# A change to a kernel

A Trainium2 kernel in raw Bass. Each change is traced through the code before it is run; then its result is given, and at the end why.

## The inputs

From the reference program:

~~~python
kernel_name = 'mk_seq_postln_d1_jaxref_r8_5696b8'
~~~

The reference program's inputs, by name, type and shape:

~~~text
L0_attn_x: float32 [8, 512, 128]
L0_attn_Wq: float32 [128, 128]
L0_attn_Wk: float32 [128, 128]
L0_attn_Wv: float32 [128, 128]
L0_attn_Wo: float32 [128, 128]
L0_ffn_gate_weight: float32 [8, 128]
L0_ffn_W1: float32 [8, 128, 512]
L0_ffn_b1: float32 [8, 512]
L0_ffn_W2: float32 [8, 512, 128]
L0_ffn_b2: float32 [8, 128]
L0_ffn_Ws1: float32 [128, 512]
L0_ffn_bs1: float32 [512]
L0_ffn_Ws2: float32 [512, 128]
L0_ffn_bs2: float32 [128]
~~~

## The kernel

This version passes the check below. Parts that the changes do not touch are left out, as marked.

~~~python
from contextlib import ExitStack
import concourse.bass as bass
from concourse import mybir
ALU = mybir.AluOpType
ACT = mybir.ActivationFunctionType
AX = mybir.AxisListType
F32 = mybir.dt.float32
F32R = mybir.dt.float32r
BF16 = mybir.dt.bfloat16
U32 = mybir.dt.uint32
I32 = mybir.dt.int32
DEBUG = False
P = 128
NB = 8
S = 512
D = 128
NH = 16
DK = 8
NG = 4
NC = S // P
NE = 8
NX = NE + 1
F = 512
NF = F // P
TOK = NB * S
NCH = TOK // P
TOPK = 2 * TOK
EPS = 1e-5
SCALE = DK ** -0.5
NEG = -1e30
SEG = {0: 0, 1: 512, 3: 896, 2: 1024}
SEGW = 1280
BSTEPS = [(0,), (1, 3), (2,)]
MAX_ORDER = (0, 3, 1, 2)
MROW = 3 * P // 4
SUM_AT, HI_AT, LO_AT = ((11, 0), (12, 0)), ((1, 1), (2, 0)), ((2, 1), (3, 0))
MISC_USERS = (
# ... lines 38 to 40 left out
MISC_AT = {name: at for name, _, at in MISC_USERS}
V_AT, AT_AT, WO_AT, XT_AT, LG_AT = (MISC_AT[k] for k in ("v", "at", "wo", "xt", "lg"))
OT_AT = (MISC_AT["ot0"], MISC_AT["ot1"])
PROJ_AT = tuple(MISC_AT[f"proj{w}"] for w in range(4))
M_AT = {MISC_AT[f"m{g}"]: g for g in range(NG)}
LATE = (("wo", D), ("gw", NE), ("ident", P), ("selo", 36), ("heads", 4), ("minus", 1), ("b1", NX * NF), ("b2", NX))
def has(t, lag):
    return not isinstance(t, int) or 0 <= t + lag < NB
def later(t, lag):
    return not isinstance(t, int) or t + lag > 0
def group_after(t, g, ahead):
    lag, g = divmod(g + ahead, NG)
    return (lag, g) if has(t, lag) else None
def maxima_of(t, s, k):
    if (which := group_after(t, s // 4, 2)) is None:
        return None
    lag, g = which
    jp, order = divmod(2 * (s % 4) + k, NC)
    return lag, g, jp, MAX_ORDER[order], 8 * g + 4 * jp + order
# ... lines 60 to 77 left out
def moe_layer(nc, xT, xr, early, late, w1, w2, sele, out, dbg=None):
    ctx = ExitStack()
    with ctx:
        def sb(name, shape, dt=F32):
            return ctx.enter_context(nc.sbuf_tensor(name, shape, dt))
        def sem(name):
            return ctx.enter_context(nc.semaphore(name))
        early_sb = sb("early_sb", [P, 5 * D + 2 * S])
        wproj = early_sb[:, 0:5 * D].rearrange("p (w d) -> p w d", w=5)
        cos_sb, sin_sb = early_sb[:, 5 * D:5 * D + S], early_sb[:, 5 * D + S:]
        late_sb = sb("late_sb", [P, sum(w for _, w in LATE)])
        wo_sb, gw_sb, id_sb, selo_sb, heads, minus, b1_sb, b2_sb = (
            late_sb[:, sum(w for _, w in LATE[:k]):sum(w for _, w in LATE[:k + 1])] for k in range(len(LATE)))
        sele_f = sb("sele_f", [NE, NE * P])
        x1 = sb("x1", [P, NCH, D])
        x1h = sb("x1h", [P, TOK], F32R)
        x1l = sb("x1l", [P, TOK], F32R)
        score = sb("score", [P, NCH, NE])
        loaded, loaded_late = sem("loaded"), sem("loaded_late")
        attention(nc, locals())
        experts(nc, locals())
def attention(nc, kept):
    (xT, xr, early, late, sele, early_sb, late_sb, sele_f, wproj, wo_sb, gw_sb, cos_sb, sin_sb, id_sb, selo_sb, heads, minus,
     x1, x1h, x1l, score, loaded, loaded_late, out, dbg) = (kept[k] for k in (
         "xT", "xr", "early", "late", "sele", "early_sb", "late_sb", "sele_f", "wproj", "wo_sb", "gw_sb", "cos_sb", "sin_sb",
         "id_sb", "selo_sb", "heads", "minus", "x1", "x1h", "x1l", "score", "loaded", "loaded_late", "out", "dbg"))
    ctx = ExitStack()
    with ctx:
        def sb(name, shape, dt=F32):
            return ctx.enter_context(nc.sbuf_tensor(name, shape, dt))
        def sem(name):
            return ctx.enter_context(nc.semaphore(name))
# ... lines 110 to 136 left out
        ps = ctx.enter_context(nc.psum_tensor("ps", [P, 8, 512], F32))
        MISC = 7
# ... lines 139 to 167 left out
        block = ctx.enter_context(nc.Block())
        def bodies(eng, body):
            for t in range(-2, 2):
                body(t)
            with eng.Fori(2, NB - 2) as t:
                body(t)
            for t in range(NB - 2, NB + 1):
                body(t)
        @block.sync
        def _(sp):
            sp.dma_start(early_sb[:], early).then_inc(loaded, 16)
            sp.dma_start(xq[:], xT[:, 0:S]).then_inc(xq_in, 16)
            sp.dma_start(late_sb[:], late).then_inc(loaded_late, 16)
            sp.dma_start(sele_f[:], sele).then_inc(loaded_late, 16)
            def after(signal, value):
                sp.wait_ge(signal, value)
                sp.sem_inc(sp_step, 1)
            def body(t):
                for g in range(NG):
                    if (which := group_after(t, g, 3)) is not None:
                        lag, to = which
                        if later(t, lag):
                            after(b_done, 48 * (t + lag - 1) + 12 * to + 12)
                        if later(t, lag) or to >= 2:
                            after(km_dve, 4 * (t + lag) + to - 1)
                            after(km_pool, 4 * (t + lag) + to - 1)
                            after(km_act, 8 * (t + lag) + 2 * to - 2)
                        elif to == 0:
                            after(stacks_ready, 1)
                        if to == 0:
                            after(rope_lo, 2 * (t + lag + 1))
                        rows = slice(32 * to, 32 * to + 32)
                        step = NG + to % 2 - to
                        for r, (first, apart) in enumerate(((1, 1), (0, 2), (1, 2))):
                            sp.dma_start(qk[32 * r:32 * r + 32, to:to + step + 1:step, :].bitcast(F32),
                                         den[rows, first:first + apart + 1:apart, :].bitcast(F32)).then_inc(fill[to], 16)
                    if g == 0 and has(t, 2) and later(t, 2):
                        after(proj_done, 4 * (t + 2))
                        sp.dma_start(xq[:], xT[:, bass.ds((t + 2) * S, S)]).then_inc(xq_in, 16)
                    if g == 0 and has(t, -1):
                        if later(t, -1):
                            after(r_done, t - 1)
                        sp.dma_start(xres[:], xr[bass.ds((t - 1) * S, S), :].rearrange("(c p) d -> p c d", p=P)).then_inc(xr_in, 16)
                    if g == 1 and has(t, 1):
                        if later(t, 1):
                            after(v_done, t + 1)
                        sp.dma_start(xv[:], xT[:, bass.ds((t + 1) * S, S)]).then_inc(xv_in, 16)
                if has(t, -1):
                    after(n_done, t)
                    sp.dma_start(x1[:, bass.ds((t - 1) * NC, NC), :], xn[:]).then_inc(x1_kept, 16)
            bodies(nc.sync, body)
            if DEBUG:
                sp.wait_ge(x1_kept, 128)
                sp.wait_ge(lg_fin, 8)
                sp.dma_start(out.rearrange("(c p) d -> p c d", p=P), x1[:]).then_inc(xr_in, 16)
                sp.dma_start(dbg, score[:]).then_inc(xr_in, 16)
                sp.wait_ge(xr_in, 160)
        @block.gpsimd
        def _(pool):
            pool.wait_ge(loaded_late, 32)
            nc.gpsimd.memset(idb[:], 0.0)
            nc.gpsimd.memset(maskb[:], 0.0)
            nc.gpsimd.memset(rmax2[:].bitcast(F32), 0.0)
            nc.gpsimd.memset(vaug[:], 0.0)
            nc.gpsimd.memset(qk[:, 0:NG, :].bitcast(F32), 0.0)
            pool.drain()
            nc.gpsimd.affine_select(out=idb[:], in_=idb[:], compare_op=ALU.not_equal, fill=1.0, base=0,
                                    pattern=[[-1, P]], channel_multiplier=1)
            nc.gpsimd.memset(vaug[:, :, :, 8:9], 1.0)
            nc.gpsimd.affine_select(out=maskb[:], in_=maskb[:], compare_op=ALU.is_ge, fill=NEG, base=0,
                                    pattern=[[-1, P]], channel_multiplier=1).then_inc(ready, 1)
            def place(t, at):
                s, k = at
                g, u = divmod(s, 4)
                if has(t, 0) and k == 1:
                    mask(t, s)
                if has(t, 2) and at in SUM_AT:
                    n, w = t + 2, SUM_AT.index(at)
                    pool.wait_ge(rope_mul, 4 * n + 2 * w + 2)
                    nc.gpsimd.tensor_tensor(rsum[:, w, :], rot[:, 0, :], rot[:, 1, :], ALU.add).then_inc(rope_sum, 1)
                if has(t, 1) and at in LO_AT:
                    n, w = t + 1, LO_AT.index(at)
                    pool.wait_ge(rope_hi, 2 * n + w + 1)
                    nc.gpsimd.tensor_tensor(den[:, 3 * w, :], rsum[:, w, :], den[:, 1 + w, :].bitcast(F32),
                                            ALU.subtract).then_inc(rope_lo, 1)
                if u == 2 and k == 0 and (which := group_after(t, g, 3)) is not None:
                    lag, to = which
                    pool.wait_ge(fill[to], 48 * (t + lag + 1))
                    nc.gpsimd.tensor_tensor(km[:, to, 2, :], qk[:, NG + to % 2, :].bitcast(F32),
                                            heads[:, 2:3].to_broadcast([P, S]), ALU.mult).then_inc(km_pool, 1)
                if u == 1 and k == 0 and (which := group_after(t, g, 3)) is not None and later(t, which[0]):
                    lag, to = which
                    pool.wait_ge(b_done, 48 * (t + lag - 1) + 12 * to + 12)
                    pool.sem_inc(pool_step, 1)
                    pool.drain()
                    nc.gpsimd.memset(qk[MROW:P, to, :].bitcast(F32), 0.0).then_inc(zeroed, 1)
                    pool.drain()
                if has(t, -1) and at == (XT_AT[0] + 1, 0):
                    pool.wait_ge(xt_out, 2 * t)
                    nc.gpsimd.tensor_tensor(x1l[:, bass.ds((t - 1) * S, S)], x1T[:],
                                            x1h[:, bass.ds((t - 1) * S, S)].bitcast(F32), ALU.subtract).then_inc(x1l_done, 1)
            def mask(t, s):
                pool.wait_ge(b_exp, 48 * t + 3 * s + 3)
                pool.sem_inc(pool_step, 1)
                for i, next_i in ((0, 1), (3, 2)):
                    first, apart = SEG[i], SEG[next_i] - SEG[i]
                    blk = pexp[:, s // 4 % 2, s % 4, first:first + 2 * apart].rearrange("p (b n) -> p b n", b=2)[:, :, 0:P]
                    nc.gpsimd.affine_select(out=blk, in_=blk, compare_op=ALU.is_ge, fill=0.0, base=0,
                                            pattern=[[0, 2], [1, P]], channel_multiplier=-1).then_inc(p_masked, 1)
            def body(t):
                for s in range(16):
                    for k in range(2):
                        place(t, (s, k))
            bodies(nc.gpsimd, body)
# ... lines 282 to 494 left out
        def _(dve):
            dve.wait_ge(loaded, 16)
            dve.wait_ge(ready, 1)
            dve.wait_ge(loaded_late, 32)
            nc.vector.tensor_copy(idr[:], id_sb)
            nc.vector.tensor_copy(qk[:, NG:, :].rearrange("p g n -> p (g n)"), minus.to_broadcast([P, 2 * S]))\
              .then_inc(stacks_ready, 1)
            def maxima(t, s, k):
                if (step := maxima_of(t, s, k)) is None:
                    return
                lag, g, jp, i, number = step
                dve.wait_ge(a_done, 32 * (t + lag) + number + 1)
                bank = 2 * (number % 2)
                nc.vector.tensor_reduce(rmax[:, g % 2, i, 2 * jp:2 * jp + 2],
                                        ps[:, bank:bank + 2, 0:P * (i + 1)], AX.X, ALU.max).then_inc(a_max, 1)
            def split_maxima(t, g, ahead):
                if (which := group_after(t, g, ahead)) is None:
                    return
                lag, g = which
                dve.drain()
                if later(t, lag) or g > 0:
                    dve.wait_ge(m_tr, 4 * (t + lag) + g)
                nc.vector.tensor_copy(rmax2[:, :, MROW:MROW + 4], rmax[:, g % 2, :, :])
                dve.drain()
                nc.vector.tensor_tensor(rmax2[:, :, MROW + 4:MROW + 8], rmax[:, g % 2, :, :],
                                        rmax2[:, :, MROW:MROW + 4].bitcast(F32), ALU.subtract).then_inc(m_split, 1)
            def place(t, at):
                s, k = at
                if s % 4 == 2 and k == 0 and (which := group_after(t, s // 4, 3)) is not None:
# ... lines 524 to 526 left out
                    nc.vector.tensor_scalar(km[:, g, j, :], qk[:, NG + g % 2, :].bitcast(F32), heads[:, j:j + 1], None,
                                            ALU.mult).then_inc(km_dve, 1)
                if has(t, 2) and at in PROJ_AT:
                    n, w = t + 2, PROJ_AT.index(at)
# ... lines 531 to 567 left out
                if has(t, -1) and at == LG_AT:
# ... lines 569 to 572 left out
                    nc.vector.tensor_tensor(lg[:], logits, lsm[:, 0, :].unsqueeze(2).to_broadcast([P, NC, NE]),
                                            ALU.subtract).then_inc(lg_sub, 1)
                    dve.wait_ge(lg_exp, t)
                    nc.vector.tensor_reduce(lsm[:, 1, :], lg[:], AX.X, ALU.add)
# ... lines 577 to 580 left out
                    nc.vector.tensor_tensor(dst, lg[:], lsm[:, 0, :].unsqueeze(2).to_broadcast([P, NC, NE]),
                                            ALU.mult).then_inc(lg_fin, 1)
                    dve.drain()
            def body(t):
                for s in range(16):
                    if s % 4 == 0:
                        split_maxima(t, s // 4, 1)
                    for k in range(2):
                        maxima(t, s, k)
                        place(t, (s, k))
            bodies(nc.vector, body)
def experts(nc, kept):
    (w1, w2, sele_f, id_sb, b1_sb, b2_sb, x1, x1h, x1l, score, out) = (
        kept[k] for k in ("w1", "w2", "sele_f", "id_sb", "b1_sb", "b2_sb", "x1", "x1h", "x1l", "score", "out"))
    NT = TOK // S
    BITS = 30
    NS = NCH * NE
    ctx = ExitStack()
    with ctx:
        def sb(name, shape, dt=F32):
            return ctx.enter_context(nc.sbuf_tensor(name, shape, dt))
        def sem(name):
            return ctx.enter_context(nc.semaphore(name))
        ones = sb("ones", [P, P])
        before = sb("before", [P, P])
        ones_row = sb("ones_row", [P, NS])
        thr, trial, cand, need = (sb(n, [P, 1]) for n in ("thr", "trial", "cand", "need"))
        count = sb("count", [P, 1])
        hit = sb("hit", [P, NS])
        equal = sb("equal", [P, NE, NCH])
        rank = sb("rank", [P, NS])
        upto = sb("upto", [P, NS])
        gate = sb("gate", [P, NCH, NE])
        gT_hi = sb("gT_hi", [NE, TOK], F32R)
        gT_lo = sb("gT_lo", [NE, TOK], F32R)
        w_stage = sb("w_stage", [P, 2, F])
        b1_cur = sb("b1_cur", [P, 2, NF])
        sel_cur = sb("sel_cur", [NE, 2, P], F32R)
        w1h, w1l, w2h, w2l = (sb(n, [P, 2, F], F32R) for n in ("w1h", "w1l", "w2h", "w2l"))
        acc = sb("acc", [P, TOK])
        h = sb("h", [P, NF, S])
        hh = sb("hh", [P, 2, NF, S], F32R)
        hl = sb("hl", [P, 2, NF, S], F32R)
# ... lines 624 to 629 left out
        pe_ps = ctx.enter_context(nc.psum_tensor("pe_ps", [P, 8, 512], F32))
        built = sem("built")
        counted, totalled = sem("counted"), sem("totalled")
        eq_done, eq_sums, gate_done = sem("eq_done"), sem("eq_sums"), sem("gate_done")
        gt_tr, gt_hi, gt_lo = sem("gt_tr"), sem("gt_hi"), sem("gt_lo")
        w_in, w_split = sem("w_in"), sem("w_split")
        up_done, gelu_done = sem("up_done"), sem("gelu_done")
        hh_done, hl_done = sem("hh_done"), sem("hl_done")
        down_done, y_done = sem("down_done"), sem("y_done")
        g_done, g_out, acc_done = sem("g_done"), sem("g_out"), sem("acc_done")
        fin_tr, fin_in, fin_ready, stored = sem("fin_tr"), sem("fin_in"), sem("fin_ready"), sem("stored")
        sp_turn = sem("sp_turn")
        block = ctx.enter_context(nc.Block())
        def after(eng, signal, value):
            if not isinstance(value, int) or value > 0:
                eng.wait_ge(signal, value)
        def all_experts(eng, expert):
            expert(0, 0)
            expert(1, 1)
            with eng.Fori(0, (NE - 2) // 2) as i:
                expert(2 * i + 2, 0)
                expert(2 * i + 3, 1)
            expert(NE, 0)
        @block.sync
        def _(sp):
            def load(e):
                sp.dma_start(w_stage[:, 0, :], w1[:, bass.ds(e * F, F)]).then_inc(w_in, 16)
                sp.dma_start(w_stage[:, 1, :], w2[:, bass.ds(e * F, F)]).then_inc(w_in, 16)
            load(0)
            def expert(e, buf):
                if isinstance(e, int) and e == NE:
                    return
                sp.wait_ge(w_split, e + 1)
                sp.sem_inc(sp_turn, 1)
                load(e + 1)
            all_experts(nc.sync, expert)
            for c in range(8):
                sp.wait_ge(fin_ready, c + 1)
                sp.dma_start(out[c * S:(c + 1) * S, :].rearrange("(c p) d -> p c d", p=P), res2[:, NC * c:NC * c + NC, :])\
                  .then_inc(stored, 16)
            sp.wait_ge(stored, 16 * 8)
        @block.gpsimd
        def _(pool):
            nc.gpsimd.memset(ones[:], 1.0)
            nc.gpsimd.memset(ones_row[:], 1.0)
            nc.gpsimd.memset(before[:], 1.0)
            pool.drain()
            nc.gpsimd.affine_select(out=before[:], in_=before[:], compare_op=ALU.is_gt, fill=0.0, base=0,
                                    pattern=[[1, P]], channel_multiplier=-1).then_inc(built, 1)
            def expert(e, buf):
                if isinstance(e, int) and e == 0:
                    return
                for t in range(NT):
                    u = NT * e + t
                    pool.wait_ge(y_done, u + 1)
                    nc.gpsimd.tensor_tensor(acc[:, t * S:(t + 1) * S], acc[:, t * S:(t + 1) * S], part[:, t % 2, :],
                                            ALU.add).then_inc(acc_done, 1)
            all_experts(nc.gpsimd, expert)
        @block.scalar
        def _(act):
            for k in range(NT):
                act.wait_ge(gt_tr, k + 1)
                nc.scalar.activation(gT_hi[:, k * S:(k + 1) * S], pe_ps[0:NE, k, :], ACT.Copy).then_inc(gt_hi, 1)
            def expert(e, buf):
                for t in range(NT):
                    u = NT * e + t
                    for f in range(NF):
                        act.wait_ge(up_done, NF * u + f + 1)
                        after(act, hl_done, NF * (u - 1) + f + 1)
                        nc.scalar.activation(h[:, f, :], pe_ps[:, f, :], ACT.Gelu_apprx_tanh,
                                             bias=b1_cur[:, buf, f:f + 1]).then_inc(gelu_done, 1)
                    if not isinstance(e, int) or e > 0:
                        act.wait_ge(g_done, u - NT + 1)
                        act.wait_ge(y_done, u - 1)
                        nc.scalar.activation(gbc[:, t % 2, :], pe_ps[:, 6, :], ACT.Copy).then_inc(g_out, 1)
            all_experts(nc.scalar, expert)
        @block.tensor
        def _(pe):
            pe.wait_ge(built, 1)
            for k in range(BITS + 1):
                pe.wait_ge(counted, k + 1)
                nc.tensor.matmul(pe_ps[:, 7, 0:1], ones[:], count[:], start=True, stop=True).then_inc(totalled, 1)
            pe.wait_ge(eq_done, 1)
            nc.tensor.matmul(pe_ps[:, 5, 0:NS], ones[:], equal[:].rearrange("p e c -> p (e c)"), start=True, stop=True)
            nc.tensor.matmul(pe_ps[:, 6, 0:NS], before[:], equal[:].rearrange("p e c -> p (e c)"),
                             start=True, stop=True).then_inc(eq_sums, 1)
            pe.wait_ge(gate_done, 1)
            for k in range(NT):
                for c in range(NC):
                    last = nc.tensor.transpose(pe_ps[0:NE, k, P * c:P * (c + 1)], gate[:, NC * k + c, :], id_sb)
                last.then_inc(gt_tr, 1)
            pe.wait_ge(gt_lo, NT)
            def down(e, buf, t):
                u = NT * e + t
                after(pe, y_done, u - 1)
                n = 0
                for f in range(NF):
                    w = slice(P * f, P * (f + 1))
                    pe.wait_ge(hl_done, NF * u + f + 1)
                    for a, b in ((w2h, hh), (w2l, hh), (w2h, hl)):
                        last = nc.tensor.matmul(pe_ps[:, 4 + t % 2, :], a[:, buf, w], b[:, t % 2, f, :],
                                                start=(n == 0), stop=(n == 3 * NF - 1))
                        n += 1
                last.then_inc(down_done, 1)
            def final(t):
                pe.wait_ge(acc_done, NT * (NE - 1) + t + 1)
                after(pe, fin_in, t)
                for c in range(NC):
                    last = nc.tensor.transpose(pe_ps[:, 7, P * c:P * (c + 1)], acc[:, t * S + P * c:t * S + P * (c + 1)], id_sb)
                last.then_inc(fin_tr, 1)
            def expert(e, buf):
                pe.wait_ge(w_split, e + 1)
                for t in range(NT):
                    u = NT * e + t
                    for f in range(NF):
                        w = slice(P * f, P * (f + 1))
                        after(pe, gelu_done, NF * (u - 1) + f + 1)
                        xs = slice(t * S, (t + 1) * S)
                        for n, (a, b) in enumerate(((w1h, x1h), (w1l, x1h), (w1h, x1l))):
                            last = nc.tensor.matmul(pe_ps[:, f, :], a[:, buf, w], b[:, xs], start=(n == 0), stop=(n == 2))
                        last.then_inc(up_done, 1)
                    if not isinstance(e, int) or e > 0:
                        if not isinstance(e, int) or u > NT:
                            pe.wait_ge(g_out, u - NT)
                        nc.tensor.matmul(pe_ps[:, 6, :], sel_cur[:, buf, :], gT_hi[:, xs], start=True, stop=False)
                        nc.tensor.matmul(pe_ps[:, 6, :], sel_cur[:, buf, :], gT_lo[:, xs], start=False, stop=True)\
                          .then_inc(g_done, 1)
                    if t > 0:
                        down(e, buf, t - 1)
                    elif not isinstance(e, int) or e > 0:
                        down(e - 1, 1 - buf, NT - 1)
                    if isinstance(e, int) and e == NE and t >= 3:
                        final(t - 3)
            all_experts(nc.tensor, expert)
            down(NE, 0, NT - 1)
            for t in range(NT - 3, NT):
                final(t)
        @block.vector
        def _(dve):
            def split(e, buf):
                dve.wait_ge(w_in, 32 * (e + 1))
                for w, hi in ((0, w1h), (1, w2h)):
                    nc.vector.tensor_copy(hi[:, buf, :], w_stage[:, w, :])
                nc.vector.tensor_copy(b1_cur[:, buf, :], b1_sb[:, bass.ds(e * NF, NF)])
                if not isinstance(e, int) or e > 0:
                    nc.vector.tensor_copy(sel_cur[:, buf, :], sele_f[:, bass.ds((e - 1) * P, P)])
                dve.drain()
                for w, hi, lo in ((0, w1h, w1l), (1, w2h, w2l)):
                    last = nc.vector.tensor_tensor(lo[:, buf, :], w_stage[:, w, :], hi[:, buf, :].bitcast(F32), ALU.subtract)
                last.then_inc(w_split, 1)
            split(0, 0)
            dve.wait_ge(built, 1)
            flat = score[:].rearrange("p c e -> p (c e)")
            nc.vector.memset(thr[:].bitcast(U32), 0)
            dve.drain()
            for k in range(BITS):
                nc.vector.tensor_scalar(trial[:].bitcast(U32), thr[:].bitcast(U32), 1 << (BITS - 1 - k), None, ALU.bitwise_or)
                dve.drain()
                nc.vector.tensor_scalar(hit[:], flat, trial[:, 0:1], 0.0, ALU.is_ge, ALU.add, accum_out=count[:])\
                  .then_inc(counted, 1)
                dve.wait_ge(totalled, k + 1)
                nc.vector.scalar_tensor_tensor(cand[:], pe_ps[:, 7, 0:1], float(TOPK), trial[:], ALU.is_ge, ALU.mult)
                dve.drain()
                nc.vector.tensor_tensor(thr[:], thr[:], cand[:], ALU.max)
                dve.drain()
            nc.vector.tensor_scalar(hit[:], flat, thr[:, 0:1], 0.0, ALU.is_gt, ALU.add, accum_out=count[:]).then_inc(counted, 1)
            nc.vector.tensor_scalar(equal[:].rearrange("p e c -> p c e"), score[:], thr[:, 0:1], None, ALU.is_equal)\
              .then_inc(eq_done, 1)
            dve.wait_ge(totalled, BITS + 1)
            nc.vector.tensor_scalar(need[:], pe_ps[:, 7, 0:1], -1.0, float(TOPK), ALU.mult, ALU.add)
            dve.wait_ge(eq_sums, 1)
            nc.vector.tensor_tensor_scan(upto[:], ones_row[:], pe_ps[:, 5, 0:NS], 0.0, ALU.mult, ALU.add)
            dve.drain()
            nc.vector.tensor_tensor(upto[:], upto[:], pe_ps[:, 5, 0:NS], ALU.subtract)
            dve.drain()
            nc.vector.tensor_tensor(rank[:], upto[:], pe_ps[:, 6, 0:NS], ALU.add)
            dve.drain()
            nc.vector.scalar_tensor_tensor(upto[:], rank[:], need[:, 0:1], equal[:].rearrange("p e c -> p (e c)"),
                                           ALU.is_lt, ALU.mult)
            dve.drain()
            nc.vector.tensor_tensor(gate[:], hit[:].rearrange("p (c e) -> p c e", e=NE),
                                    upto[:].rearrange("p (e c) -> p c e", e=NE), ALU.add)
            dve.drain()
            nc.vector.tensor_tensor(gate[:], gate[:], score[:], ALU.mult).then_inc(gate_done, 1)
            for k in range(NT):
                dve.wait_ge(gt_hi, k + 1)
                nc.vector.tensor_tensor(gT_lo[:, k * S:(k + 1) * S], pe_ps[0:NE, k, :], gT_hi[:, k * S:(k + 1) * S].bitcast(F32),
                                        ALU.subtract).then_inc(gt_lo, 1)
            def gated(e, t):
                u = NT * e + t
                dve.wait_ge(down_done, u + 1)
                if isinstance(e, int) and e == 0:
                    nc.vector.tensor_scalar(acc[:, t * S:(t + 1) * S], pe_ps[:, 4 + t % 2, :], b2_sb[:, 0:1], None, ALU.add)\
                      .then_inc(y_done, 1)
                    return
                dve.wait_ge(g_out, u - NT + 1)
                after(dve, acc_done, u - NT - 1)
                nc.vector.scalar_tensor_tensor(part[:, t % 2, :], pe_ps[:, 4 + t % 2, :], b2_sb[:, bass.ds(e, 1)],
                                               gbc[:, t % 2, :], ALU.add, ALU.mult).then_inc(y_done, 1)
            def final(t):
                dve.wait_ge(fin_tr, t + 1)
                rows = res2[:, NC * t:NC * (t + 1), :].rearrange("p c d -> p (c d)")
                nc.vector.tensor_tensor(rows, pe_ps[:, 7, :], x1[:, NC * t:NC * (t + 1), :].rearrange("p c d -> p (c d)"),
                                        ALU.add).then_inc(fin_in, 1)
                dve.drain()
                for c in range(NC * t, NC * (t + 1)):
                    nc.vector.bn_stats(bst2[:, c, :], res2[:, c, :])
                dve.drain()
                for c in range(NC * t, NC * (t + 1)):
                    nc.vector.bn_aggr(bag2[:, c, :], bst2[:, c, :])
            def expert(e, buf):
                for t in range(NT):
                    u = NT * e + t
                    after(dve, down_done, u - 1)
                    for f in range(NF + 1):
                        if f < NF:
                            dve.wait_ge(gelu_done, NF * u + f + 1)
                            nc.vector.tensor_copy(hh[:, t % 2, f, :], h[:, f, :]).then_inc(hh_done, 1)
                        if f > 0:
                            dve.wait_ge(hh_done, NF * u + f)
                            nc.vector.tensor_tensor(hl[:, t % 2, f - 1, :], h[:, f - 1, :],
                                                    hh[:, t % 2, f - 1, :].bitcast(F32), ALU.subtract).then_inc(hl_done, 1)
                    if t > 0:
                        gated(e, t - 1)
                    elif not isinstance(e, int) or e > 0:
                        gated(e - 1, NT - 1)
                    if t == 3 and (not isinstance(e, int) or e < NE):
                        split(e + 1, 1 - buf)
                    if isinstance(e, int) and e == NE and t >= 3:
                        final(t - 3)
# ... lines 860 to 879 left out
def kernel(**inputs):
# ... lines 881 to 884 left out
    flat = x.reshape(TOK, D)
# ... lines 886 to 890 left out
    w1 = np.concatenate([f["Ws1"][None], f["W1"]], 0).transpose(1, 0, 2).reshape(D, NX * F)
    w2 = np.concatenate([f["Ws2"][None], f["W2"]], 0).reshape(NX, NF, P, D).transpose(2, 0, 1, 3).reshape(P, NX * F)
# ... lines 893 to 899 left out
    sele = np.zeros((NE, NE, P), np.float32)
    for e in range(NE):
        sele[e, e] = 1.0
    row = np.arange(P)
    wproj = np.concatenate([g["Wq"][dense].T, g["Wq"][other].T, g["Wk"][dense].T, g["Wk"][other].T, g["Wv"].T], 1)
    heads = (row[:, None] % 4 == np.arange(4)).astype(np.float32)
    minus = -((row >= MROW) & (row < MROW + 8)).astype(np.float32)[:, None]
# ... lines 907 to 909 left out
        xT=flat.T, xr=flat, early=np.concatenate([wproj, cos, sin], 1),
        late=np.concatenate([parts[name] for name, _ in LATE], 1), w1=w1, w2=w2, sele=sele.reshape(NE, NE * P),
# ... lines 912 to 914 left out
    aps = {k: nc.dram_tensor(k, v.shape, mybir.dt.from_np(v.dtype), kind="ExternalInput").ap() for k, v in arrays.items()}
    out = nc.dram_tensor("y", (TOK, D), F32, kind="ExternalOutput").ap()
    dbg = nc.dram_tensor("dbg", (P, NCH, NE), F32, kind="ExternalOutput").ap() if DEBUG else None
# ... lines 918 to 921 left out
~~~

## The check

Each version is built for the chip and then run in the instruction-level simulator with its race detector on. The run must end, and the outputs must be finite and agree with the reference within bounds. A version can fail by a data race, a semaphore race, a deadlock, NaN or inf, wrong values, a read of memory that it has not written, or a refusal by the build. The simulator fills memory that was never written with NaN and refuses most reads of bytes that still belong to an earlier tile.

## Change 1, to the kernel above

~~~diff
--- before.py
+++ after.py
@@ -88,18 +88,19 @@
         late_sb = sb("late_sb", [P, sum(w for _, w in LATE)])
         wo_sb, gw_sb, id_sb, selo_sb, heads, minus, b1_sb, b2_sb = (
             late_sb[:, sum(w for _, w in LATE[:k]):sum(w for _, w in LATE[:k + 1])] for k in range(len(LATE)))
-        sele_f = sb("sele_f", [NE, NE * P])
+        w_stage = sb("w_stage", [P, 2, F])
         x1 = sb("x1", [P, NCH, D])
         x1h = sb("x1h", [P, TOK], F32R)
         x1l = sb("x1l", [P, TOK], F32R)
         score = sb("score", [P, NCH, NE])
         loaded, loaded_late = sem("loaded"), sem("loaded_late")
+        w_in = sem("w_in")
         attention(nc, locals())
         experts(nc, locals())
 def attention(nc, kept):
-    (xT, xr, early, late, sele, early_sb, late_sb, sele_f, wproj, wo_sb, gw_sb, cos_sb, sin_sb, id_sb, selo_sb, heads, minus,
+    (xT, xr, early, late, early_sb, late_sb, w1, w2, w_stage, w_in, wproj, wo_sb, gw_sb, cos_sb, sin_sb, id_sb, selo_sb, heads, minus,
      x1, x1h, x1l, score, loaded, loaded_late, out, dbg) = (kept[k] for k in (
-         "xT", "xr", "early", "late", "sele", "early_sb", "late_sb", "sele_f", "wproj", "wo_sb", "gw_sb", "cos_sb", "sin_sb",
+         "xT", "xr", "early", "late", "early_sb", "late_sb", "w1", "w2", "w_stage", "w_in", "wproj", "wo_sb", "gw_sb", "cos_sb", "sin_sb",
          "id_sb", "selo_sb", "heads", "minus", "x1", "x1h", "x1l", "score", "loaded", "loaded_late", "out", "dbg"))
     ctx = ExitStack()
     with ctx:
@@ -178,7 +179,8 @@
             sp.dma_start(early_sb[:], early).then_inc(loaded, 16)
             sp.dma_start(xq[:], xT[:, 0:S]).then_inc(xq_in, 16)
             sp.dma_start(late_sb[:], late).then_inc(loaded_late, 16)
-            sp.dma_start(sele_f[:], sele).then_inc(loaded_late, 16)
+            sp.dma_start(w_stage[:, 0, :], w1[:, 0:F]).then_inc(w_in, 16)
+            sp.dma_start(w_stage[:, 1, :], w2[:, 0:F]).then_inc(w_in, 16)
             def after(signal, value):
                 sp.wait_ge(signal, value)
                 sp.sem_inc(sp_step, 1)
@@ -224,7 +226,7 @@
                 sp.wait_ge(xr_in, 160)
         @block.gpsimd
         def _(pool):
-            pool.wait_ge(loaded_late, 32)
+            pool.wait_ge(loaded_late, 16)
             nc.gpsimd.memset(idb[:], 0.0)
             nc.gpsimd.memset(maskb[:], 0.0)
             nc.gpsimd.memset(rmax2[:].bitcast(F32), 0.0)
@@ -495,7 +497,7 @@
         def _(dve):
             dve.wait_ge(loaded, 16)
             dve.wait_ge(ready, 1)
-            dve.wait_ge(loaded_late, 32)
+            dve.wait_ge(loaded_late, 16)
             nc.vector.tensor_copy(idr[:], id_sb)
             nc.vector.tensor_copy(qk[:, NG:, :].rearrange("p g n -> p (g n)"), minus.to_broadcast([P, 2 * S]))\
               .then_inc(stacks_ready, 1)
@@ -590,10 +592,11 @@
                         place(t, (s, k))
             bodies(nc.vector, body)
 def experts(nc, kept):
-    (w1, w2, sele_f, id_sb, b1_sb, b2_sb, x1, x1h, x1l, score, out) = (
-        kept[k] for k in ("w1", "w2", "sele_f", "id_sb", "b1_sb", "b2_sb", "x1", "x1h", "x1l", "score", "out"))
+    (w1, w2, sele, w_stage, w_in, id_sb, b1_sb, b2_sb, x1, x1h, x1l, score, out) = (
+        kept[k] for k in ("w1", "w2", "sele", "w_stage", "w_in", "id_sb", "b1_sb", "b2_sb", "x1", "x1h", "x1l", "score", "out"))
     NT = TOK // S
-    BITS = 30
+    ROUNDS = 15
+    TRIES = 4
     NS = NCH * NE
     ctx = ExitStack()
     with ctx:
@@ -604,8 +607,10 @@
         ones = sb("ones", [P, P])
         before = sb("before", [P, P])
         ones_row = sb("ones_row", [P, NS])
-        thr, trial, cand, need = (sb(n, [P, 1]) for n in ("thr", "trial", "cand", "need"))
-        count = sb("count", [P, 1])
+        sele_f = sb("sele_f", [NE, NE * P])
+        thr, need = sb("thr", [P, 1]), sb("need", [P, 1])
+        trial, cand, count = (sb(n, [P, TRIES]) for n in ("trial", "cand", "count"))
+        steps = sb("steps", [P, ROUNDS, TRIES])
         hit = sb("hit", [P, NS])
         equal = sb("equal", [P, NE, NCH])
         rank = sb("rank", [P, NS])
@@ -613,7 +618,6 @@
         gate = sb("gate", [P, NCH, NE])
         gT_hi = sb("gT_hi", [NE, TOK], F32R)
         gT_lo = sb("gT_lo", [NE, TOK], F32R)
-        w_stage = sb("w_stage", [P, 2, F])
         b1_cur = sb("b1_cur", [P, 2, NF])
         sel_cur = sb("sel_cur", [NE, 2, P], F32R)
         w1h, w1l, w2h, w2l = (sb(n, [P, 2, F], F32R) for n in ("w1h", "w1l", "w2h", "w2l"))
@@ -632,10 +636,12 @@
         counted, totalled = sem("counted"), sem("totalled")
         eq_done, eq_sums, gate_done = sem("eq_done"), sem("eq_sums"), sem("gate_done")
         gt_tr, gt_hi, gt_lo = sem("gt_tr"), sem("gt_hi"), sem("gt_lo")
-        w_in, w_split = sem("w_in"), sem("w_split")
+        w_split, sele_in = sem("w_split"), sem("sele_in")
         up_done, gelu_done = sem("up_done"), sem("gelu_done")
         hh_done, hl_done = sem("hh_done"), sem("hl_done")
+        hl_shared = sem("hl_shared")
         down_done, y_done = sem("down_done"), sem("y_done")
+        y_shared = sem("y_shared")
         g_done, g_out, acc_done = sem("g_done"), sem("g_out"), sem("acc_done")
         fin_tr, fin_in, fin_ready, stored = sem("fin_tr"), sem("fin_in"), sem("fin_ready"), sem("stored")
         sp_turn = sem("sp_turn")
@@ -643,6 +649,16 @@
         def after(eng, signal, value):
             if not isinstance(value, int) or value > 0:
                 eng.wait_ge(signal, value)
+        def hidden_split(eng, u, f):
+            if isinstance(u, int) and u < NT:
+                after(eng, hl_shared, NF * u + f + 1 if u >= 0 else 0)
+            else:
+                eng.wait_ge(hl_done, NF * (u - NT) + f + 1)
+        def output_read(eng, u):
+            if isinstance(u, int) and u < NT:
+                after(eng, y_shared, u + 1)
+            else:
+                eng.wait_ge(y_done, u - NT + 1)
         def all_experts(eng, expert):
             expert(0, 0)
             expert(1, 1)
@@ -655,7 +671,7 @@
             def load(e):
                 sp.dma_start(w_stage[:, 0, :], w1[:, bass.ds(e * F, F)]).then_inc(w_in, 16)
                 sp.dma_start(w_stage[:, 1, :], w2[:, bass.ds(e * F, F)]).then_inc(w_in, 16)
-            load(0)
+            sp.dma_start(sele_f[:], sele).then_inc(sele_in, 16)
             def expert(e, buf):
                 if isinstance(e, int) and e == NE:
                     return
@@ -677,55 +693,74 @@
             nc.gpsimd.affine_select(out=before[:], in_=before[:], compare_op=ALU.is_gt, fill=0.0, base=0,
                                     pattern=[[1, P]], channel_multiplier=-1).then_inc(built, 1)
             def expert(e, buf):
-                if isinstance(e, int) and e == 0:
-                    return
                 for t in range(NT):
                     u = NT * e + t
-                    pool.wait_ge(y_done, u + 1)
+                    if isinstance(e, int) and e == 0:
+                        after(pool, down_done, u - 1)
+                        for f in range(NF):
+                            pool.wait_ge(hh_done, NF * u + f + 1)
+                            nc.gpsimd.tensor_tensor(hl[:, t % 2, f, :], h[:, f, :], hh[:, t % 2, f, :].bitcast(F32),
+                                                    ALU.subtract).then_inc(hl_shared, 1)
+                        continue
+                    if isinstance(e, int) and e == 1:
+                        pool.wait_ge(y_shared, t + 1)
+                    pool.wait_ge(y_done, u - NT + 1)
                     nc.gpsimd.tensor_tensor(acc[:, t * S:(t + 1) * S], acc[:, t * S:(t + 1) * S], part[:, t % 2, :],
                                             ALU.add).then_inc(acc_done, 1)
             all_experts(nc.gpsimd, expert)
         @block.scalar
         def _(act):
-            for k in range(NT):
-                act.wait_ge(gt_tr, k + 1)
-                nc.scalar.activation(gT_hi[:, k * S:(k + 1) * S], pe_ps[0:NE, k, :], ACT.Copy).then_inc(gt_hi, 1)
+            def shared_output(t):
+                act.wait_ge(down_done, t + 1)
+                nc.scalar.activation(acc[:, t * S:(t + 1) * S], pe_ps[:, 4 + t % 2, :], ACT.Identity, bias=b2_sb[:, 0:1])\
+                  .then_inc(y_shared, 1)
             def expert(e, buf):
                 for t in range(NT):
                     u = NT * e + t
                     for f in range(NF):
                         act.wait_ge(up_done, NF * u + f + 1)
-                        after(act, hl_done, NF * (u - 1) + f + 1)
+                        hidden_split(act, u - 1, f)
                         nc.scalar.activation(h[:, f, :], pe_ps[:, f, :], ACT.Gelu_apprx_tanh,
                                              bias=b1_cur[:, buf, f:f + 1]).then_inc(gelu_done, 1)
+                    if isinstance(e, int) and e == 0 and t > 0:
+                        shared_output(t - 1)
+                    if isinstance(e, int) and e == 1 and t == 0:
+                        shared_output(NT - 1)
+                        for k in range(NT):
+                            act.wait_ge(gt_tr, k + 1)
+                            nc.scalar.activation(gT_hi[:, k * S:(k + 1) * S], pe_ps[0:NE, 6 + k % 2, :], ACT.Copy)\
+                              .then_inc(gt_hi, 1)
                     if not isinstance(e, int) or e > 0:
                         act.wait_ge(g_done, u - NT + 1)
-                        act.wait_ge(y_done, u - 1)
+                        after(act, y_done, u - NT - 1)
                         nc.scalar.activation(gbc[:, t % 2, :], pe_ps[:, 6, :], ACT.Copy).then_inc(g_out, 1)
             all_experts(nc.scalar, expert)
         @block.tensor
         def _(pe):
             pe.wait_ge(built, 1)
-            for k in range(BITS + 1):
-                pe.wait_ge(counted, k + 1)
-                nc.tensor.matmul(pe_ps[:, 7, 0:1], ones[:], count[:], start=True, stop=True).then_inc(totalled, 1)
-            pe.wait_ge(eq_done, 1)
-            nc.tensor.matmul(pe_ps[:, 5, 0:NS], ones[:], equal[:].rearrange("p e c -> p (e c)"), start=True, stop=True)
-            nc.tensor.matmul(pe_ps[:, 6, 0:NS], before[:], equal[:].rearrange("p e c -> p (e c)"),
-                             start=True, stop=True).then_inc(eq_sums, 1)
-            pe.wait_ge(gate_done, 1)
-            for k in range(NT):
-                for c in range(NC):
-                    last = nc.tensor.transpose(pe_ps[0:NE, k, P * c:P * (c + 1)], gate[:, NC * k + c, :], id_sb)
-                last.then_inc(gt_tr, 1)
-            pe.wait_ge(gt_lo, NT)
+            def total(r):
+                pe.wait_ge(counted, r + 1)
+                nc.tensor.matmul(pe_ps[:, 7, 0:TRIES], ones[:], count[:], start=True, stop=True).then_inc(totalled, 1)
+            def ties():
+                pe.wait_ge(eq_done, 1)
+                nc.tensor.matmul(pe_ps[:, 6, 0:NS], ones[:], equal[:].rearrange("p e c -> p (e c)"), start=True, stop=True)
+                nc.tensor.matmul(pe_ps[:, 6, NS:2 * NS], before[:], equal[:].rearrange("p e c -> p (e c)"),
+                                 start=True, stop=True, skip_group_check=True).then_inc(eq_sums, 1)
+            def gates():
+                pe.wait_ge(gate_done, 1)
+                for k in range(NT):
+                    after(pe, gt_lo, k - 1)
+                    for c in range(NC):
+                        last = nc.tensor.transpose(pe_ps[0:NE, 6 + k % 2, P * c:P * (c + 1)], gate[:, NC * k + c, :], id_sb)
+                    last.then_inc(gt_tr, 1)
+                pe.wait_ge(gt_lo, NT)
             def down(e, buf, t):
                 u = NT * e + t
-                after(pe, y_done, u - 1)
+                output_read(pe, u - 2)
                 n = 0
                 for f in range(NF):
                     w = slice(P * f, P * (f + 1))
-                    pe.wait_ge(hl_done, NF * u + f + 1)
+                    hidden_split(pe, u, f)
                     for a, b in ((w2h, hh), (w2l, hh), (w2h, hl)):
                         last = nc.tensor.matmul(pe_ps[:, 4 + t % 2, :], a[:, buf, w], b[:, t % 2, f, :],
                                                 start=(n == 0), stop=(n == 3 * NF - 1))
@@ -748,6 +783,13 @@
                         for n, (a, b) in enumerate(((w1h, x1h), (w1l, x1h), (w1h, x1l))):
                             last = nc.tensor.matmul(pe_ps[:, f, :], a[:, buf, w], b[:, xs], start=(n == 0), stop=(n == 2))
                         last.then_inc(up_done, 1)
+                        if isinstance(e, int) and e == 0 and f in (1, 3) and 2 * t + f // 2 < ROUNDS:
+                            total(2 * t + f // 2)
+                    if isinstance(e, int) and e == 0 and t == NT - 1:
+                        total(ROUNDS)
+                        ties()
+                    if isinstance(e, int) and e == 1 and t == 0:
+                        gates()
                     if not isinstance(e, int) or e > 0:
                         if not isinstance(e, int) or u > NT:
                             pe.wait_ge(g_out, u - NT)
@@ -772,56 +814,67 @@
                     nc.vector.tensor_copy(hi[:, buf, :], w_stage[:, w, :])
                 nc.vector.tensor_copy(b1_cur[:, buf, :], b1_sb[:, bass.ds(e * NF, NF)])
                 if not isinstance(e, int) or e > 0:
+                    if isinstance(e, int) and e == 1:
+                        dve.wait_ge(sele_in, 16)
                     nc.vector.tensor_copy(sel_cur[:, buf, :], sele_f[:, bass.ds((e - 1) * P, P)])
                 dve.drain()
                 for w, hi, lo in ((0, w1h, w1l), (1, w2h, w2l)):
                     last = nc.vector.tensor_tensor(lo[:, buf, :], w_stage[:, w, :], hi[:, buf, :].bitcast(F32), ALU.subtract)
                 last.then_inc(w_split, 1)
+            flat = score[:].rearrange("p c e -> p (c e)")
+            def count_round(r):
+                nc.vector.tensor_tensor(trial[:].bitcast(U32), thr[:].bitcast(U32).to_broadcast([P, TRIES]),
+                                        steps[:, r, :].bitcast(U32), ALU.bitwise_or)
+                dve.drain()
+                for k in range(1, TRIES):
+                    last = nc.vector.tensor_scalar(hit[:], flat, trial[:, k:k + 1], 0.0, ALU.is_ge, ALU.add,
+                                                   accum_out=count[:, k:k + 1])
+                last.then_inc(counted, 1)
+            def end_round(r):
+                dve.wait_ge(totalled, r + 1)
+                nc.vector.scalar_tensor_tensor(cand[:], pe_ps[:, 7, 0:TRIES], float(TOPK), trial[:], ALU.is_ge, ALU.mult)
+                dve.drain()
+                nc.vector.tensor_reduce(thr[:], cand[:], AX.X, ALU.max)
+                dve.drain()
+            def count_ties():
+                nc.vector.tensor_scalar(hit[:], flat, thr[:, 0:1], 0.0, ALU.is_gt, ALU.add, accum_out=count[:, 1:2])\
+                  .then_inc(counted, 1)
+                nc.vector.tensor_scalar(equal[:].rearrange("p e c -> p c e"), score[:], thr[:, 0:1], None, ALU.is_equal)\
+                  .then_inc(eq_done, 1)
+            def make_gates():
+                dve.wait_ge(totalled, ROUNDS + 1)
+                nc.vector.tensor_scalar(need[:], pe_ps[:, 7, 1:2], -1.0, float(TOPK), ALU.mult, ALU.add)
+                dve.wait_ge(eq_sums, 1)
+                nc.vector.tensor_tensor_scan(upto[:], ones_row[:], pe_ps[:, 6, 0:NS], 0.0, ALU.mult, ALU.add)
+                dve.drain()
+                nc.vector.tensor_tensor(upto[:], upto[:], pe_ps[:, 6, 0:NS], ALU.subtract)
+                dve.drain()
+                nc.vector.tensor_tensor(rank[:], upto[:], pe_ps[:, 6, NS:2 * NS], ALU.add)
+                dve.drain()
+                nc.vector.scalar_tensor_tensor(upto[:], rank[:], need[:, 0:1], equal[:].rearrange("p e c -> p (e c)"),
+                                               ALU.is_lt, ALU.mult)
+                dve.drain()
+                nc.vector.tensor_tensor(gate[:], hit[:].rearrange("p (c e) -> p c e", e=NE),
+                                        upto[:].rearrange("p (e c) -> p c e", e=NE), ALU.add)
+                dve.drain()
+                nc.vector.tensor_tensor(gate[:], gate[:], score[:], ALU.mult).then_inc(gate_done, 1)
+            def gate_rests():
+                for k in range(NT):
+                    dve.wait_ge(gt_hi, k + 1)
+                    nc.vector.tensor_tensor(gT_lo[:, k * S:(k + 1) * S], pe_ps[0:NE, 6 + k % 2, :],
+                                            gT_hi[:, k * S:(k + 1) * S].bitcast(F32), ALU.subtract).then_inc(gt_lo, 1)
             split(0, 0)
+            nc.vector.memset(thr[:].bitcast(U32), 0)
+            nc.vector.memset(count[:], float(TOPK))
+            for r in range(ROUNDS):
+                for k in range(TRIES):
+                    nc.vector.memset(steps[:, r, k:k + 1].bitcast(U32), k << 2 * (ROUNDS - 1 - r))
             dve.wait_ge(built, 1)
-            flat = score[:].rearrange("p c e -> p (c e)")
-            nc.vector.memset(thr[:].bitcast(U32), 0)
             dve.drain()
-            for k in range(BITS):
-                nc.vector.tensor_scalar(trial[:].bitcast(U32), thr[:].bitcast(U32), 1 << (BITS - 1 - k), None, ALU.bitwise_or)
-                dve.drain()
-                nc.vector.tensor_scalar(hit[:], flat, trial[:, 0:1], 0.0, ALU.is_ge, ALU.add, accum_out=count[:])\
-                  .then_inc(counted, 1)
-                dve.wait_ge(totalled, k + 1)
-                nc.vector.scalar_tensor_tensor(cand[:], pe_ps[:, 7, 0:1], float(TOPK), trial[:], ALU.is_ge, ALU.mult)
-                dve.drain()
-                nc.vector.tensor_tensor(thr[:], thr[:], cand[:], ALU.max)
-                dve.drain()
-            nc.vector.tensor_scalar(hit[:], flat, thr[:, 0:1], 0.0, ALU.is_gt, ALU.add, accum_out=count[:]).then_inc(counted, 1)
-            nc.vector.tensor_scalar(equal[:].rearrange("p e c -> p c e"), score[:], thr[:, 0:1], None, ALU.is_equal)\
-              .then_inc(eq_done, 1)
-            dve.wait_ge(totalled, BITS + 1)
-            nc.vector.tensor_scalar(need[:], pe_ps[:, 7, 0:1], -1.0, float(TOPK), ALU.mult, ALU.add)
-            dve.wait_ge(eq_sums, 1)
-            nc.vector.tensor_tensor_scan(upto[:], ones_row[:], pe_ps[:, 5, 0:NS], 0.0, ALU.mult, ALU.add)
-            dve.drain()
-            nc.vector.tensor_tensor(upto[:], upto[:], pe_ps[:, 5, 0:NS], ALU.subtract)
-            dve.drain()
-            nc.vector.tensor_tensor(rank[:], upto[:], pe_ps[:, 6, 0:NS], ALU.add)
-            dve.drain()
-            nc.vector.scalar_tensor_tensor(upto[:], rank[:], need[:, 0:1], equal[:].rearrange("p e c -> p (e c)"),
-                                           ALU.is_lt, ALU.mult)
-            dve.drain()
-            nc.vector.tensor_tensor(gate[:], hit[:].rearrange("p (c e) -> p c e", e=NE),
-                                    upto[:].rearrange("p (e c) -> p c e", e=NE), ALU.add)
-            dve.drain()
-            nc.vector.tensor_tensor(gate[:], gate[:], score[:], ALU.mult).then_inc(gate_done, 1)
-            for k in range(NT):
-                dve.wait_ge(gt_hi, k + 1)
-                nc.vector.tensor_tensor(gT_lo[:, k * S:(k + 1) * S], pe_ps[0:NE, k, :], gT_hi[:, k * S:(k + 1) * S].bitcast(F32),
-                                        ALU.subtract).then_inc(gt_lo, 1)
+            count_round(0)
             def gated(e, t):
                 u = NT * e + t
                 dve.wait_ge(down_done, u + 1)
-                if isinstance(e, int) and e == 0:
-                    nc.vector.tensor_scalar(acc[:, t * S:(t + 1) * S], pe_ps[:, 4 + t % 2, :], b2_sb[:, 0:1], None, ALU.add)\
-                      .then_inc(y_done, 1)
-                    return
                 dve.wait_ge(g_out, u - NT + 1)
                 after(dve, acc_done, u - NT - 1)
                 nc.vector.scalar_tensor_tensor(part[:, t % 2, :], pe_ps[:, 4 + t % 2, :], b2_sb[:, bass.ds(e, 1)],
@@ -845,13 +898,26 @@
                         if f < NF:
                             dve.wait_ge(gelu_done, NF * u + f + 1)
                             nc.vector.tensor_copy(hh[:, t % 2, f, :], h[:, f, :]).then_inc(hh_done, 1)
+                        if isinstance(e, int) and e == 0:
+                            if f in (1, 3) and 2 * t + f // 2 < ROUNDS:
+                                r = 2 * t + f // 2
+                                end_round(r)
+                                if r + 1 < ROUNDS:
+                                    count_round(r + 1)
+                                else:
+                                    count_ties()
+                            continue
                         if f > 0:
                             dve.wait_ge(hh_done, NF * u + f)
                             nc.vector.tensor_tensor(hl[:, t % 2, f - 1, :], h[:, f - 1, :],
                                                     hh[:, t % 2, f - 1, :].bitcast(F32), ALU.subtract).then_inc(hl_done, 1)
-                    if t > 0:
+                    if isinstance(e, int) and e == 0 and t == NT - 1:
+                        make_gates()
+                    if isinstance(e, int) and e == 1 and t == 0:
+                        gate_rests()
+                    if (t > 0 and (not isinstance(e, int) or e > 0)):
                         gated(e, t - 1)
-                    elif not isinstance(e, int) or e > 0:
+                    elif t == 0 and (not isinstance(e, int) or e > 1):
                         gated(e - 1, NT - 1)
                     if t == 3 and (not isinstance(e, int) or e < NE):
                         split(e + 1, 1 - buf)
~~~

### Trace

1. The hunks, in order.
- `moe_layer`: `sele_f` leaves the outer scope; `w_stage` and `w_in` enter it.
- `attention`: new names are unpacked. Its sync queue loads `w_stage` (two DMAs on `w_in`) in place of `sele_f`. Two `loaded_late` waits drop from 32 to 16.
- `experts` setup: `ROUNDS = 15`, `TRIES = 4`, `sele_f` local, `trial, cand, count` as [P, 4], new `steps`. New semaphores are `sele_in`, `hl_shared` and `y_shared`; helpers `hidden_split` and `output_read`.
- Sync: `load(0)` becomes the `sele_f` load.
- Pool: for expert 0 it writes `hl`; for later experts the `y_done` counts shift by NT.
- Scalar: `shared_output` writes `acc` from banks 4/5; the `gT_hi` copies move into expert 1, t = 0, reading banks 6/7.
- Tensor: `total`, `ties` and `gates` move inside the expert loop, using banks 7, 6 and 6/7.
- Vector: the search runs in rounds inside expert 0, with `make_gates` after t = 7; `gate_rests` goes in expert 1, t = 0; `gated` skips expert 0.

2. Early loads. Does `w_stage` hold expert 0's weights before `split(0, 0)`? Two DMAs add 16 each to `w_in`, and `dve.wait_ge(w_in, 32 * (e + 1))` at e = 0 asks for 32, the full count of both. `load(1)` waits for `w_split` 1, so it cannot mix into that count. `sele_f` is first read in `split(1, 1)` behind `dve.wait_ge(sele_in, 16)`. Only the `late_sb` DMA now raises `loaded_late`, and both printed waits ask 16. Lines 282 to 494 are left out, so any further wait there cannot be checked. Space: `w_stage` and `sele_f` are 4096 B per partition each and trade places; `steps` adds 240 B and the three wider tiles 36 B. The growth is small.

3. The search. `trial` = `thr` OR `k << 2 * (ROUNDS - 1 - r)`. Round 0 tries k << 28, round 7 k << 14, round 14 k << 0: the same thirty bits as before. Column 0 of `count` stays at 8192 per partition, so its total of 1048576 passes `is_ge` 8192 and `cand[0]` is `thr`. The `tensor_reduce` with max then picks the largest passing trial. Every column is initialised by `memset(count[:], float(TOPK))`. The final count uses column 1, and `need` reads `pe_ps[:, 7, 1:2]`. The arithmetic agrees with the old search.

4. The round counts. `counted` rises once per `count_round` (15 times) and once in `count_ties`: 16. `total(r)` waits r + 1; `total(15)` waits 16, and `make_gates` waits `totalled` 16. At t = 0, f = 1 Tensor runs `total(0)`, Vector having run `count_round(0)` before the loop. At t = 3 the rounds are 6 and 7: `counted` 7 comes from Vector's f = 3 slot at t = 2, so Tensor's wait before up(3, 2) is met. At t = 7, f = 1 round 14 ends and `count_ties` follows; `total(15)` and `ties()` come after Tensor's f loop. No cycle in expert 0.

5. Search memory. Is `count` overwritten under a matmul? `end_round` waits `totalled` r + 1 before the next `count_round`. Bank 7 is read by `cand`, then drained, before the next `counted`. In `ties`, 2 * NS = 512 fp32 columns fill bank 6 exactly. The second `start=True` clears bits but not data, as the Trainium skill states for PSUM, so the first sums remain readable. `make_gates` feeds one PSUM operand per instruction. `hit` is written by three Vector instructions in a row, none of which reads it; Vector is a strict FIFO, though the Trainium skill does not say how a detector treats such overwrites.

6. Expert 0's hidden and output path. At t = 0 Pool waits `hh_done` 1 to 4 and raises `hl_shared` to 4; at t = 3 it waits `down_done` 2 before reusing buffer 1, last read by down(1). Scalar's GELU at u waits `hl_shared` 4(u - 1) + f + 1 before overwriting `h`, and Pool's subtraction follows `hh_done`, so both readers have finished. down(u) waits `y_shared` u - 1 through `output_read(pe, u - 2)`. Scalar's `shared_output(u - 2)` supplies it at iteration u - 1. Those lines order banks 4 and 5.

7. Expert 1, t = 0, Tensor. `pe.wait_ge(w_split, e + 1)` needs 2; `split(1, 1)` ran at t = 3. Up f = 0..3 needs `gelu_done` 29 to 32, from t = 7. Then `gates()`, then the two bank 6 matmuls, and only then `down(e - 1, 1 - buf, NT - 1)`. How many `down_done` increments precede this call? Expert 0 at t = 0 issues none, at t = 1..7 it issues down(0)..down(6): seven. The eighth is the call placed after `gates()`.

8. `gates()` by hand. k = 0: value -1, no wait; transposes into bank 6, `gt_tr` 1. k = 1: value 0, no wait; bank 7, `gt_tr` 2. k = 2: `after(pe, gt_lo, k - 1)` waits `gt_lo` 1. Its only producer is `gate_rests` on Vector, whose k = 0 waits `dve.wait_ge(gt_hi, k + 1)`, that is `gt_hi` 1. Who raises `gt_hi`?

9. Scalar at expert 1, t = 0. The four GELUs for u = 8 wait `up_done` 33 to 36 and `hl_shared` 29 to 32, all reachable. Next comes `shared_output(NT - 1)`, whose first line is `act.wait_ge(down_done, t + 1)` with t = 7: `down_done` 8. The `gT_hi` copies that raise `gt_hi` stand after that call on the same queue.

10. The circle: Scalar waits `down_done` 8, which Tensor raises only after `gates()`. Tensor waits in `gates()` at k = 2 for `gt_lo` 1. Vector waits for `gt_hi` 1, which Scalar raises only after the `down_done` 8 wait. Could another path break it? `down_done` is incremented only by `last.then_inc(down_done, 1)` in `down`, and `down` for u = 7 is called only from that `elif`. Tensor's reordering pulls weight loads ahead, not matmuls, and a semaphore wait holds the queue. The old kernel finished the transposes before any expert, so its waits could not form this circle. Timing does not matter.

11. Remaining places. Expert 1's Pool waits `y_shared` t + 1 and `y_done` u - 7, so `acc` is initialised before being added to. Vector's `hl_done` starts at u = 8 and `hidden_split` subtracts NT, so those counts match. In the final phase `acc_done` still counts experts 1 to 8, 64 in total, and `final` waits 57 to 64. `tensor_tensor` on Pool touches only SBUF; the PSUM reads are on Scalar and Vector.

12. Weighing. The printed search, memory ordering and expert 0 path show no earlier fault. The circle of step 10 is met on every schedule as expert 1 begins, before any output is stored. Unseen lines and builder acceptance of the new operands leave slight doubt. The forecast is a hang, with Scalar on `down_done` 8, Tensor on `gt_lo` 1 and Vector on `gt_hi` 1.

Verdict before the run: it deadlocks (chance of passing: 3 in 100).

### Result

The version failed with a data race.

~~~text
RaceCondition: Single-core race (core 0)
WRITE(hit) without proper synchronization with prior op WRITE(hit) which is DVE instruction #751, but this WRITE is only synchronized with DVE instructions through #750.
Prior Instruction I-8643 : DVE TensorScalarPtr out=[dt.float32@hit_set:[[256, 128], [1, 256]], dt.float32@count_set+1:[[4, 128], [1, 1]]] in=[dt.float32@score_set:[[256, 128], [1, 256]], dt.float32@trial_set+1:[[4, 128], [1, 1]], 0] op0=AluOpType.is_ge reverse0=False op1=AluOpType.add reverse1=False apply_transpose=False is_tensor_scalar_addr=False is_scalar_tensor_tensor=False is_tensor_tensor_scan=False negate_second_output=False 
Current Instruction I-8644 : DVE TensorScalarPtr out=[dt.float32@hit_set:[[256, 128], [1, 256]], dt.float32@count_set+2:[[4, 128], [1, 1]]] in=[dt.float32@score_set:[[256, 128], [1, 256]], dt.float32@trial_set+2:[[4, 128], [1, 1]], 0] op0=AluOpType.is_ge reverse0=False op1=AluOpType.add reverse1=False apply_transpose=False is_tensor_scalar_addr=False is_scalar_tensor_tensor=False is_tensor_tensor_scan=False negate_second_output=False 
~~~

## Trying a fix

Both printed instructions are DVE `tensor_scalar` calls of one `count_round`: I-8643 reads `trial_set+1` and writes `count_set+1`, I-8644 reads `trial_set+2` and writes `count_set+2`, and both write all of `hit`. The earlier one is #751, while the later is synchronized only through #750. The change's `for k in range(1, TRIES):` loop has no drain between its three calls; the old search reached its next `hit` write after `totalled` and drains. A completion fence is needed before each write, so the drain belongs inside the loop. It also completes the earlier `count` columns before `counted` rises. Steps 7 to 10 hold as well: Scalar waits for `down_done` 8 before the copies that let Tensor leave `gates()`. Copying `gT_hi` before `shared_output(NT - 1)` breaks that circle and keeps Tensor's order.

~~~diff
--- before.py
+++ after.py
@@ -726,9 +726,9 @@
                         shared_output(t - 1)
                     if isinstance(e, int) and e == 1 and t == 0:
-                        shared_output(NT - 1)
                         for k in range(NT):
                             act.wait_ge(gt_tr, k + 1)
                             nc.scalar.activation(gT_hi[:, k * S:(k + 1) * S], pe_ps[0:NE, 6 + k % 2, :], ACT.Copy)\
                               .then_inc(gt_hi, 1)
+                        shared_output(NT - 1)
                     if not isinstance(e, int) or e > 0:
                         act.wait_ge(g_done, u - NT + 1)
@@ -826,6 +826,6 @@
                 nc.vector.tensor_tensor(trial[:].bitcast(U32), thr[:].bitcast(U32).to_broadcast([P, TRIES]),
                                         steps[:, r, :].bitcast(U32), ALU.bitwise_or)
-                dve.drain()
                 for k in range(1, TRIES):
+                    dve.drain()
                     last = nc.vector.tensor_scalar(hit[:], flat, trial[:, k:k + 1], 0.0, ALU.is_ge, ALU.add,
                                                    accum_out=count[:, k:k + 1])
~~~

Each write of `hit` now follows a drain. Scalar supplies `gt_hi` 1 to 8 without `down_done` 8, so Tensor finishes `gates()`, issues down(7) and feeds `shared_output(7)`. The next user of bank 5, down(9), waits for `y_shared` 8, and down(8) needs only 7, already raised in expert 0. No semaphore total or allocation changes. What remains is a fault later in the run that the race hid; the recounted buffer waits show none, so a pass is likely. Chance of passing: 84 in 100.

The patched version passed the check.

The pass shows that both orders are accepted together; neither hunk was run alone, and the patched version was not run on a chip. The Scalar swap cures the circle. The drain orders overwrites whose values nobody reads. "A completion fence is needed before each write" is too strong: separate slices of a wider `hit` would do for the second and third writes of a round.

## Why change 1 failed

Two writes of the same bytes on one engine, Tensor aside, need a drain or a wait between them: this is the checker's rule, and program order does not supply it. Before the change each round wrote `hit` once. Only the checker objects to this pair, since the rounds' `hit` values are never read and the counts go to separate columns.

The second fault's rule is that a queue must not wait for a signal that another queue raises only after work it still owes. The old kernel finished the gate transposes before any expert.

The trace in hindsight. Step 5 went wrong. It met the exact place, "`hit` is written by three Vector instructions in a row, none of which reads it", then left it open on "strict FIFO". Queue order was given too much weight, although the code drains between dependent Vector instructions elsewhere in the search, and the Trainium skill says on its Vector engine page that the DRAIN after each op is not a data-visibility fence. Step 12's "no earlier fault" is therefore false for this check: `count_round(0)` runs before expert 0.

The circle of steps 7 to 10 follows from the printed waits, but it lies in expert 1 and the failing run stopped before it; it would hang a chip too.

To carry over. When a change repeats an instruction that has a discarded full-size output, check that scratch output for overlapping writes on the same engine, since this checker wants a drain, a wait or separate bytes between them. Rank such a pair by where it first executes, before any later deadlock, and mend both.
